# A change to a kernel

A Trainium2 kernel in raw Bass. Each change is traced through the code before it is run; then its result is given, and at the end why.

## The inputs

From the reference program:

~~~python
kernel_name = 'mk_gnn_resnorm_d2_gnn_r64_693cf9'
~~~

The reference program's inputs, by name, type and shape:

~~~text
x: float32 [100000, 64]
src: int32 [50000]
dst: int32 [50000]
edge_type_64: int32 [50000]
edge_weight1: float32 [50000, 1]
L0_gnn_W1l: float32 [64, 64]
L0_gnn_b1l: float32 [64]
L0_gnn_W1r: float32 [64, 64]
L0_gnn_g1: float32 [64]
L0_gnn_beta1: float32 [64]
L0_gnn_W2l: float32 [64, 64]
L0_gnn_b2l: float32 [64]
L0_gnn_W2r: float32 [64, 64]
L0_gnn_g2: float32 [64]
L0_gnn_beta2: float32 [64]
L1_gnn_basis: float32 [64, 64, 64]
L1_gnn_comp: float32 [64, 64]
L1_gnn_bias: float32 [64]
L1_gnn_res_w: float32 [64, 64]
L1_gnn_res_b: float32 [64]
L1_gnn_gamma: float32 [64]
L1_gnn_beta: float32 [64]
~~~

## The kernel

This version passes the check below. Parts that the changes do not touch are left out, as marked.

~~~python
import concourse.bass as bass
from concourse import mybir
from contextlib import ExitStack
N = 100000
E = 50000
D = 64
R = 64
B = 64
EPS = 1e-5
P = 128
TILES = -(-E // (8 * P)) * 8
LAST_TILE = E // P
LAST_ROWS = E - LAST_TILE * P
BLOCKS = 4
# ... lines 15 to 21 stand in the diff
J = 16
CH = P * J
CHUNKS = -(-N // CH)
PLAST = (N - (CHUNKS - 1) * CH) // J
assert PLAST * J == N - (CHUNKS - 1) * CH and CHUNKS == SUPERS and TILES % 8 == 0
TRASH = N
DUMP = N + 1
TROWS = CHUNKS * CH
assert TROWS >= DUMP + 2 * P
fp32 = mybir.dt.float32
bf16 = mybir.dt.bfloat16
i32 = mybir.dt.int32
ALU = mybir.AluOpType
ACT = mybir.ActivationFunctionType
AX = mybir.AxisListType
ds = bass.ds
VECS = ["b1", "g1", "be1", "b2", "g2", "be2", "bias", "res_b", "gamma", "beta"]
class Scope:
    def __init__(self, nc, tag):
        self.nc, self.tag, self.stack, self.sems = nc, tag, ExitStack(), []
    def sb(self, name, shape, dt=fp32):
        return self.stack.enter_context(self.nc.sbuf_tensor(f"{self.tag}_{name}", shape, dt))
    def ps(self, name, shape, dt=fp32):
        return self.stack.enter_context(self.nc.psum_tensor(f"{self.tag}_{name}", shape, dt))
    def sem(self, name):
        self.sems.append(self.nc.alloc_semaphore(f"{self.tag}_{name}"))
# ... lines 48 to 58 left out
def tile_rows(tensor, first, count, partitions=P, each=J):
    return tensor[ds(first, count), :].rearrange("(p j) d -> p (j d)", j=each)
def bc(ap, shape, axis):
    return ap.unsqueeze(axis).to_broadcast(shape)
class Chain:
    def __init__(self, eng, sem):
        self.eng, self.sem, self.n = eng, sem, 0
    def __call__(self, ins):
        self.n += 1
        ins.then_inc(self.sem, 1)
        self.eng.wait_ge(self.sem, self.n)
class Persistent:
    def __init__(self, s):
# ... lines 72 to 74 left out
        self.before = s.sb("before", [P, 2, 2 * P])
        self.beforeb = s.sb("beforeb", [P, P], bf16)
        self.iota_rel = s.sb("iota_rel", [P, R])
        self.iota_half = s.sb("iota_half", [P, HB])
        self.dumpcol = s.sb("dumpcol", [P, 2])
        self.srcidx = s.sb("srcidx", [P, TILES], i32)
        self.dcol = s.sb("dcol", [P, TILES])
        self.ddump = s.sb("ddump", [P, TILES])
        self.rec = s.sb("rec", [P, TILES, 4])
        self.posidx = s.sb("posidx", [P, TILES], i32)
        self.wst1 = s.sb("wst1", [P, D])
        self.wst2 = s.sb("wst2", [P, D])
        self.wblk = s.sb("wblk", [P, 4, P])
        self.gcols = s.sb("gcols", [P, 4])
        self.vecs = s.sb("vecs", [P, len(VECS), D])
        self.eps = s.sb("eps", [P, 1])
        self.inv = s.sb("inv", [P, CHUNKS * J])
        self.bnab = s.sb("bnab", [P, 2, D])
        self.zero = s.sb("zero", [P, J * (D + 1)])
        self.biases = s.sb("biases", [P, J, D])
        self.srcidx2 = s.sb("srcidx2", [P, RTILES], i32)
# ... lines 96 to 102 stand in the diff
    def __init__(self, s):
        self.onehot = s.sb("onehot", [P, TILES, R], bf16)
        self.base = s.sb("base", [P, R])
        self.pos = s.sb("pos", [P, TILES])
def setup_phase(nc, g, sort, io, dr, t1_filled):
    s = Scope(nc, "su")
    with s:
        rows_i = s.sb("rows_i", [TB, 3, BLOCKS, P], i32)
        rows_f = s.sb("rows_f", [TB, 4, BLOCKS, P])
        wnat = s.sb("wnat", [D, 5, 2 * D])
        cent = s.sb("cent", [D, D])
        comp = s.sb("comp", [R, B])
        compT = s.sb("compT", [B, R])
        basis = s.sb("basis", [B, D * D])
        wrel = s.sb("wrel", [R, D * D])
        bsum = s.sb("bsum", [P, 2])
        recpad = s.sb("recpad", [P, RTILES, 4])
        ps_edge = [s.ps(f"ps_edge{a}", [P, TILES]) for a in range(4)]
        ps_w = s.ps("ps_w", [P, 5, D])
        ps_ct = s.ps("ps_ct", [B, R])
        ps_rel = s.ps("ps_rel", [R, 512])
        ps_count = s.ps("ps_count", [P, 8, R])
        tcol = s.sb("tcol", [P, TILES])
        count = s.sb("count", [P, R])
        count_i = s.sb("count_i", [P, R], i32)
        halves_i = s.sb("halves_i", [P, R], i32)
        halves_f = s.sb("halves_f", [P, R])
        hend = s.sb("hend", [P, R])
        cmp = s.sb("cmp", [P, HB, R])
        htype = s.sb("htype", [P, HB])
        htype_i = s.sb("htype_i", [P, HB], i32)
# ... lines 134 to 150 left out
        stored = s.sem("stored")
# ... lines 152 to 157 left out
        def _(sp):
            sp.wait_ge(rows_padded, 4)
            full = 3 * TB * P
            for k, name in enumerate(["src", "dst", "edge_type_64", "edge_weight1"]):
                flat = io[name] if k < 3 else io[name].rearrange("e o -> (e o)")
                rows = rows_i[:, k] if k < 3 else rows_f[:, 3]
                sp.dma_start(rows[:, 0:3, :],
                             flat[0:full].rearrange("(b r p) -> r b p", b=3, p=P)).then_inc(edges_loaded, 16)
                rest = LAST_TILE - 3 * TB
                sp.dma_start(rows[0:rest, 3, :],
                             flat[full:full + rest * P].rearrange("(r p) -> r p", p=P)).then_inc(edges_loaded, 16)
                sp.dma_start(rows[rest:rest + 1, 3, 0:LAST_ROWS],
                             flat[full + rest * P:E].rearrange("(r p) -> r p", p=LAST_ROWS)).then_inc(edges_loaded, 16)
# ... lines 171 to 173 left out
            sp.dma_start(comp[:, :], io["L1_gnn_comp"][:, :]).then_inc(basis_loaded, 16)
            sp.dma_start(basis[:, :], io["L1_gnn_basis"].rearrange("b i o -> b (i o)")).then_inc(basis_loaded, 16)
            for k, name in enumerate(["L0_gnn_b1l", "L0_gnn_g1", "L0_gnn_beta1", "L0_gnn_b2l", "L0_gnn_g2",
                                      "L0_gnn_beta2", "L1_gnn_bias", "L1_gnn_res_b", "L1_gnn_gamma",
                                      "L1_gnn_beta"]):
                sp.dma_start(g.vecs[:, k, :],
                             io[name].unsqueeze(0).to_broadcast([P, D])).then_inc(vectors_loaded, 16)
            for k, name in enumerate(["L0_gnn_g1", "L0_gnn_beta1", "L0_gnn_g2", "L0_gnn_beta2"]):
                for h in range(2):
                    sp.dma_start(g.gcols[h * D:(h + 1) * D, k:k + 1], io[name].unsqueeze(1)).then_inc(stored, 16)
            sp.wait_ge(recpad_set, 2)
            sp.dma_start(dr["recs"].rearrange("(p t) f -> p (t f)", p=P),
                         recpad[:, :, :].rearrange("p t f -> p (t f)")).then_inc(stored, 16)
            sp.wait_ge(rows_converted, 1)
# ... lines 188 to 198 stand in the diff
            step(nc.gpsimd.memset(g.ident[:, :], 0.0))
            step(nc.gpsimd.affine_select(out=g.ident[:, :], in_=g.ident[:, :], compare_op=ALU.not_equal, fill=1.0,
                                         base=0, pattern=[[-1, P]], channel_multiplier=1))
            step(nc.gpsimd.memset(g.before[:, :, :], 1.0))
            for i in range(2):
                nc.gpsimd.affine_select(out=g.before[:, i, :], in_=g.before[:, i, :], compare_op=ALU.is_gt, fill=0.0,
                                        base=-P * i, pattern=[[1, 2 * P]], channel_multiplier=-1)
            nc.gpsimd.iota(g.iota_rel[:, :], [[1, R]], base=0, channel_multiplier=0,
                           allow_small_or_imprecise_dtypes=True)
            nc.gpsimd.iota(g.iota_half[:, :], [[P, HB]], base=0, channel_multiplier=1,
                           allow_small_or_imprecise_dtypes=True)
            nc.gpsimd.iota(g.dumpcol[:, :], [[P, 2]], base=DUMP, channel_multiplier=1,
                           allow_small_or_imprecise_dtypes=True).then_inc(consts_made, 1)
        @block.tensor
        def _(pe):
# ... lines 214 to 227 left out
            nc.tensor.transpose(ps_ct[:, :], comp[:, :], g.ident[0:R, 0:R]).then_inc(comp_turned, 1)
# ... lines 229 to 241 left out
        def _(act):
            act.wait_ge(zero_set, 1)
            with act.Fori(0, CHUNKS) as c:
                act.dma_start(tile_rows(dr["t1"], c * CH, CH), g.zero[:, :]).then_inc(t1_filled, 16)
            act.wait_ge(comp_turned, 1)
            nc.scalar.copy(compT[:, :], ps_ct[:, :]).then_inc(comp_copied, 1)
            for k in range(8):
                act.wait_ge(rel_made, k + 1)
                nc.scalar.copy(wrel[:, k * 512:(k + 1) * 512], ps_rel[:, :]).then_inc(rel_copied, 1)
        @block.vector
        def _(dve):
            step = Chain(dve, dve_steps)
            nc.vector.memset(g.zero[:, :], 0.0).then_inc(zero_set, 1)
            for k, pad in enumerate([0, TRASH, R]):
# ... lines 256 to 263 left out
            step(nc.vector.memset(g.wblk[:, :, :], 0.0))
            step(nc.vector.memset(g.rec[:, :, 3:4], 0.0))
# ... lines 266 to 268 left out
            nc.vector.tensor_scalar(cent[:, :], g.ident[0:D, 0:D], -1.0 / D, None, ALU.add).then_inc(centering_made, 1)
            for h in range(2):
                half = slice(h * D, (h + 1) * D)
                nc.vector.tensor_scalar(g.wblk[half, 3, half], g.ident[half, half], -1.0 / D, None, ALU.add)
            nc.vector.tensor_copy(g.beforeb[:, :], g.before[:, 0, 0:P])
            dve.wait_ge(vectors_loaded, 160)
            for j, name in enumerate(["b1", "b2"]):
                step(nc.vector.tensor_reduce(bsum[:, j:j + 1], g.vec(name), AX.X, ALU.add))
                step(nc.vector.tensor_scalar(bsum[:, j:j + 1], bsum[:, j:j + 1], -1.0 / D, None, ALU.mult))
                step(nc.vector.tensor_scalar(g.vec(name), g.vec(name), bsum[:, j:j + 1], None, ALU.add))
            dve.wait_ge(columns_made, 1)
            nc.vector.tensor_copy(g.srcidx[:, :], ps_edge[0][:, :])
            step(nc.vector.tensor_copy(g.dcol[:, :], ps_edge[1][:, :]))
            step(nc.vector.tensor_copy(tcol[:, :], ps_edge[2][:, :]))
            for q in range(4):
                t = slice(q * TB, (q + 1) * TB)
                nc.vector.tensor_tensor(sort.onehot[:, t, :], bc(g.iota_rel[:, :], [P, TB, R], 1),
                                        bc(tcol[:, t], [P, TB, R], 2), ALU.is_equal).then_inc(onehot_made, 1)
            for f, a in enumerate([0, 1, 3]):
                nc.vector.tensor_copy(g.rec[:, :, f], ps_edge[a][:, :])
            nc.vector.tensor_tensor(g.ddump[:, :].rearrange("p (g j) -> p g j", j=2),
                                    bc(g.dumpcol[:, :], [P, TILES // 2, 2], 1),
                                    g.dcol[:, :].rearrange("p (g j) -> p g j", j=2), ALU.subtract)
            dve.wait_ge(weights_turned, 1)
            nc.vector.tensor_copy(g.wst1[:, :], ps_w[:, 0, :])
            nc.vector.tensor_copy(g.wst2[:, :], ps_w[:, 1, :])
            for k in range(3):
                for h in range(2):
                    nc.vector.tensor_copy(g.wblk[h * D:(h + 1) * D, k, h * D:(h + 1) * D],
                                          ps_w[h * D:(h + 1) * D, 2 + k, :])
            nc.vector.tensor_copy(g.biases[:, :, :], bc(g.vec("bias"), [P, J, D], 1))
            dve.wait_ge(counted, 1)
# ... lines 301 to 307 stand in the diff
            step(nc.vector.tensor_tensor(cmp[:, :, :], bc(g.iota_half[:, :], [P, HB, R], 2),
                                         bc(hend[:, :], [P, HB, R], 1), ALU.is_ge))
            step(nc.vector.tensor_reduce(htype[:, :], cmp[:, :, :], AX.X, ALU.add))
            nc.vector.tensor_scalar(htype_i[:, :], htype[:, :], float(R - 1), float(D), ALU.min,
                                    ALU.mult).then_inc(types_made, 1)
def edge_phase(nc, g, tag, x, dst_rows, srcidx, dcol, ddump, table, width, wst, lin_out, wblk, lin_bias, supers,
               wcol=None, wrel=None, sort=None, table_filled=None, fill=None, x0=None, xc_out=None):
    s = Scope(nc, tag)
    relation = wrel is not None
    degree = width > D
    with s:
        XD = 0 if relation else D
        xg = s.sb("xg", [P, 4, 2, D + 2 * XD])
        xb = s.sb("xb", [P, 2, 2, P]) if relation else None
        gidx = s.sb("gidx", [P, 4, 2], i32)
        sidx = s.sb("sidx", [P, 4, 2], i32)
        first = s.sb("first", [P, 4, 2])
        drow = s.sb("drow", [P, 4, 2 * P])
        same = s.sb("same", [P, 4, 2, 2 * P])
        dup = s.sb("dup", [P, 4, 2, 2 * P], bf16)
        Z = 2 if relation else 1
        zs = s.sb("zs", [P, 2, Z, 2 * P])
        outs = s.sb("outs", [P, 4, 2, width])
        wslot = s.sb("wslot", [P, 4, 2, D]) if relation else None
# ... lines 332 to 336 left out
        if sort:
            work = s.sb("work", [P, 4, R])
            pos_i = s.sb("pos_i", [P, TILES], i32)
            tile_i = s.sb("tile_i", [P, TILES], i32)
            slot_i = s.sb("slot_i", [P, TILES], i32)
# ... lines 342 to 344 left out
        ps_r = s.ps("ps_r", [P, 5, R])
        ps_t = s.ps("ps_t", [P, 512])
        ps_l = s.ps("ps_l", [P, 512])
        drow_loaded = [s.sem(f"drow_loaded{q}") for q in range(4)]
        gathered = [s.sem(f"gathered{q}") for q in range(4)]
        w_loaded = [s.sem(f"w_loaded{q}") for q in range(4)] if relation else None
# ... lines 351 to 353 left out
        select_ready = s.sem("select_ready")
# ... lines 355 to 358 left out
        spread = s.sem("spread") if relation else z_ready
# ... lines 360 to 373 left out
        xc_scaled, xc_ready, xc_stored = s.sem("xc_scaled"), s.sem("xc_ready"), s.sem("xc_stored")
        block = s.block()
        last_super = supers - 1
        def over_supers(eng, body):
            cuts = sorted({0, 1, CHUNKS - 2, CHUNKS - 1, CHUNKS, CHUNKS + 1, last_super, supers})
            for a, b in zip(cuts, cuts[1:]):
                if b > supers:
                    break
                if b - a == 1:
                    body(a, a)
                else:
                    with eng.Fori(a, b) as c:
                        body(c, a)
        def parts(at):
# ... lines 388 to 416 stand in the diff
                        sp.dma_start(tile_rows(fill[0], c * CH, CH), fill[1]).then_inc(filled, 16)
            over_supers(sp, body)
            if fill is not None:
                sp.wait_ge(filled, 16 * CHUNKS)
        @block.gpsimd
        def _(pool):
            def gather(c, q, used):
                grp = 4 * c + q
                pool.wait_ge(gidx_ready, grp + 1)
                if used:
                    pool.wait_ge(spread, grp - 3)
                else:
                    pool.wait_ge(xg_zeroed, 1)
                pool.sem_inc(pool_tick, 1)
# ... lines 431 to 438 left out
            def body(c, at):
                for q in range(4):
                    if q < 1:
                        gather(c, q + 3, at > 0)
                    elif at < last_super:
                        gather(c + 1, q - 1, True)
                    grp = 4 * c + q
                    pool.wait_ge(sidx_ready, grp + 1)
                    pool.wait_ge(out_copied, grp + 1)
                    if at > 0 or q > 0:
                        pool.wait_ge(scattered, 32 * grp)
                    pool.sem_inc(pool_tick, 1)
                    for j in range(2):
                        pool.indirect_dma_start(out=table[:, :],
                                                out_offset=bass.IndirectOffsetOnAxis(ap=sidx[:, q, j:j + 1], axis=0),
                                                in_=outs[:, q, j, :], in_offset=None,
                                                compute_op=ALU.add).then_inc(scattered, 16)
# ... lines 456 to 458 left out
        def _(dve):
            nc.vector.memset((xb if relation else xg)[:, :, :, :], 0.0).then_inc(xg_zeroed, 1)
            def stage_gather(c, q, used):
                grp = 4 * c + q
                if used:
                    dve.wait_ge(gathered[q], 32 * c)
                nc.vector.tensor_copy(gidx[:, q, :], srcidx[:, ds(2 * grp, 2)]).then_inc(gidx_ready, 1)
            def select(c, q, used):
                grp = 4 * c + q
                dve.wait_ge(drow_loaded[q], 16 * (c + 1))
                if used:
                    dve.wait_ge(z_ready, grp - 3)
                for i in range(2):
                    col = ds(2 * grp + i, 1)
                    if wcol is None:
                        nc.vector.tensor_scalar(same[:, q, i, :], drow[:, q, :], dcol[:, col], None, ALU.is_equal)
                    else:
                        nc.vector.tensor_scalar(same[:, q, i, :], drow[:, q, :], dcol[:, col], wcol[:, col],
                                                ALU.is_equal, ALU.mult)
                for i in range(2):
                    col = ds(2 * grp + i, 1)
                    last = nc.vector.scalar_tensor_tensor(dup[:, q, i, :], drow[:, q, :], dcol[:, col],
                                                          g.before[:, i, :], ALU.is_equal, ALU.mult)
                last.then_inc(select_ready, 1)
            def place(c, h):
# ... lines 484 to 487 left out
                nc.vector.tensor_tensor(work[:, :, :], ps_r[:, 0:4, :], bc(sort.base[:, :], [P, 4, R], 1),
                                        ALU.add).then_inc(summed, 1)
                dve.wait_ge(summed, b + 1)
                nc.vector.tensor_tensor(sort.base[:, :], sort.base[:, :], ps_r[:, 4, :],
                                        ALU.add).then_inc(rank_used, 1)
                nc.vector.tensor_tensor(work[:, :, :], work[:, :, :], sort.onehot[:, ds(4 * b, 4), :],
                                        ALU.mult).then_inc(masked, 1)
                dve.wait_ge(masked, b + 1)
                nc.vector.tensor_reduce(sort.pos[:, ds(4 * b, 4)], work[:, :, :], AX.X, ALU.add).then_inc(placed, 1)
            def centre_sum(c, at):
# ... lines 498 to 501 left out
                nc.vector.tensor_tensor(xr[0:n, :], xr[0:n, :], xf[0:n, :, :].rearrange("p a b -> p (a b)"),
                                        ALU.add).then_inc(xc_summed, 1)
                dve.wait_ge(xc_summed, c + 1)
                nc.vector.tensor_reduce(xmean[0:n, :], x3, AX.X, ALU.add).then_inc(xc_meaned, 1)
# ... lines 506 to 512 left out
            def body(c, at):
                for q in range(4):
                    if q < 1:
                        stage_gather(c, q + 3, at > 0)
                    elif at < last_super:
# ... lines 518 to 520 left out
                    elif at < last_super:
                        select(c + 1, 0, True)
                    grp = 4 * c + q
                    cols = ds(2 * grp, 2)
                    dve.wait_ge(dups_counted, grp + 1)
                    nc.vector.scalar_tensor_tensor(first[:, q, :], ps_d[:, :], 1.0,
                                                   ddump[:, cols], ALU.min, ALU.mult).then_inc(dups_read, 1)
                    dve.wait_ge(dups_read, grp + 1)
                    if at > 0:
                        dve.wait_ge(scattered, 32 * (grp - 3))
                    nc.vector.tensor_tensor(sidx[:, q, :], first[:, q, :], dcol[:, cols],
                                            ALU.add).then_inc(sidx_ready, 1)
# ... lines 533 to 536 left out
                    if parts(at) and q >= 2:
# ... lines 538 to 541 left out
                        nc.vector.tensor_tensor(
                            lf[0:n, h * 512:(h + 1) * 512].rearrange("p (j d) -> p j d", d=D),
                            ps_l[0:n, :].rearrange("p (j d) -> p j d", d=D),
                            bc(lin_bias[0:n, :], [n, 8, D], 1), ALU.add).then_inc(lin_done, 1)
            over_supers(dve, body)
            if sort:
                dve.wait_ge(placed, 2 * SUPERS)
                step = Chain(dve, last_steps)
                step(nc.vector.tensor_copy(pos_i[:, :], sort.pos[:, :]))
                step(nc.vector.tensor_scalar(tile_i[:, :], pos_i[:, :], 7, None, ALU.arith_shift_right))
                step(nc.vector.tensor_scalar(slot_i[:, :], pos_i[:, :], P - 1, None, ALU.bitwise_and))
                nc.vector.scalar_tensor_tensor(g.posidx[:, :], slot_i[:, :], float(RTILES), tile_i[:, :], ALU.mult,
                                               ALU.add)
        @block.tensor
        def _(pe):
            def rank(c, h):
# ... lines 558 to 560 left out
                nc.tensor.matmul(ps_r[:, 0:4, :], g.beforeb[:, :], sort.onehot[:, ds(4 * b, 4), :],
                                 start=True, stop=False)
                for k in range(1, 4):
                    nc.tensor.matmul(ps_r[:, k:4, :], g.onesb[:, :], sort.onehot[:, ds(4 * b, 4 - k), :],
                                     start=False, stop=(k == 3))
                for k in range(4):
                    last = nc.tensor.matmul(ps_r[:, 4, :], g.onesb[:, :], sort.onehot[:, ds(4 * b + k, 1), :],
                                            start=(k == 0), stop=(k == 3))
                last.then_inc(ranked, 1)
            def body(c, at):
                for q in range(4):
                    grp, a = 4 * c + q, q % 2
# ... lines 573 to 575 left out
                    pe.wait_ge(select_ready, grp + 1)
                    if at > 0 or q > 0:
                        pe.wait_ge(dups_read, grp)
# ... lines 579 to 584 left out
                    if ready:
                        pe.wait_ge(out_copied, grp - 1)
# ... lines 587 to 592 left out
                    if relation:
                        pe.wait_ge(spread, grp + 1)
                    else:
                        pe.wait_ge(gathered[q], 32 * (c + 1))
                    if ready:
                        pe.wait_ge(z_copied, grp - 1)
                    for i in range(2):
                        last = nc.tensor.matmul(ps_z[a][:, i if relation else 0, :],
                                                xb[:, a, i, :] if relation else xg[:, q, i, (1 - i) * D:(3 - i) * D],
                                                same[:, q, i, :], start=(relation or i == 0),
                                                stop=(relation or i == 1))
# ... lines 604 to 608 left out
                        if at > 0 or q > 0:
                            pe.wait_ge(turned_copied, 2 * c + q)
                        for k in range(4):
                            last = nc.tensor.transpose(ps_t[:, k * n:(k + 1) * n], xf[0:n, 4 * q + k, :],
                                                       g.ident[0:n, 0:n])
                        last.then_inc(turned, 1)
                    if n and q >= 2:
                        h = q - 2
                        pe.wait_ge(turned_copied, 2 * c + h + 1)
                        if at > 0 or h > 0:
                            pe.wait_ge(lin_done, 2 * c + h)
                        for k in range(4):
                            last = nc.tensor.matmul(ps_l[0:n, k * P:(k + 1) * P], xt[:, h, k * n:(k + 1) * n],
                                                    wblk, start=True, stop=True)
# ... lines 623 to 629 stand in the diff
                                                    zs[:, a, i, j * P:(j + 1) * P],
                                                    wslot[:, q, i, :] if relation else wst[:, :],
                                                    start=(i == 0), stop=(i == Z - 1))
                    last.then_inc(out_ready, 1)
            over_supers(pe, body)
        @block.scalar
        def _(act):
            def spread_rows(c, q, old):
                grp, a = 4 * c + q, q % 2
                act.wait_ge(gathered[q], 32 * (c + 1))
                act.wait_ge(xg_zeroed, 1)
                if old:
                    act.wait_ge(z_ready, grp - 1)
                for h in range(2):
                    rows = slice(h * HALF, (h + 1) * HALF)
                    last = nc.scalar.copy(xb[rows, a, :, h * D:(h + 1) * D], xg[rows, q, :, :])
                last.then_inc(spread, 1)
            def load_rows(c, at):
                n = parts(at)
                act.dma_start(xf[0:n, :, :].rearrange("p a b -> p (a b)"), chunk(x, c, at)).then_inc(xf_loaded, 16)
            def load_other(c, at):
                act.dma_start(xr[0:parts(at), :], chunk(x0, c, at)).then_inc(xr_loaded, 16)
            load_rows(0, 0)
            if x0 is not None:
                load_other(0, 0)
            if relation:
                spread_rows(0, 0, False)
            def body(c, at):
                for q in range(4):
                    grp, a = 4 * c + q, q % 2
                    if relation and q < 3:
# ... lines 661 to 668 stand in the diff
                    nc.scalar.copy(zs[:, a, :, :], ps_z[a][:, :, :]).then_inc(z_copied, 1)
                    n = parts(at)
                    if n and q < 2:
                        act.wait_ge(turned, 2 * c + q + 1)
                        if at > 0:
                            act.wait_ge(lin_ready, 2 * c + q - 1)
                        nc.scalar.copy(xt[:, q, 0:4 * n], ps_t[:, 0:4 * n]).then_inc(turned_copied, 1)
                    act.wait_ge(out_ready, grp + 1)
                    if at > 0:
                        act.wait_ge(scattered, 32 * (grp - 3))
                    nc.scalar.copy(outs[:, q, :, :].rearrange("p j w -> p (j w)"),
                                   ps_o[a][:, 0:2 * width]).then_inc(out_copied, 1)
                    if q == 0 and parts(at - 1):
                        act.wait_ge(lin_done, 2 * c)
# ... lines 683 to 695 left out
            if parts(last_super):
# ... lines 697 to 703 left out
def over_chunks(eng, stages):
    deepest = max(lag for _, lag in stages)
    def step(s, j, fixed):
        for stage, lag in stages:
            if fixed and not 0 <= s - lag < CHUNKS:
                continue
            n = PLAST if fixed and s - lag == CHUNKS - 1 else P
            stage(s - lag, (j - lag) % DEEP, n, s - lag if fixed else PEEL)
    for t in range(PEEL):
        step(t, t % DEEP, True)
    with eng.Fori(PEEL // DEEP, (CHUNKS - 1) // DEEP) as k:
        for j in range(DEEP):
            step(DEEP * k + j, j, False)
    for t in range(CHUNKS - 1, CHUNKS + deepest):
        step(t, t % DEEP, True)
def wide(ap, n, row=D):
    return ap[0:n, :].rearrange("p (j d) -> p j d", d=row)
class RecordScatter:
    def __init__(self, nc, g, s, table, first_tile):
        self.nc, self.g, self.table, self.first_tile = nc, g, table, first_tile
        self.idx = s.sb("rec_idx", [P, DEEP, 4], i32)
# ... lines 725 to 731 left out
    def stage(self, eng):
        def run(c, j, n, age):
            if age >= DEEP:
                eng.wait_ge(self.landed[j], self.done(c, j))
            cols = ds(4 * c + self.first_tile, 4)
# ... lines 737 to 741 left out
    def scatter(self, pool):
        def run(c, j, n, age):
            pool.wait_ge(self.staged, c + 1)
            pool.sem_inc(self.tick, 1)
            for k in self.tiles(c):
                rows = P
                if isinstance(c, int) and self.first_tile + 4 * c + k == LAST_TILE:
                    rows = LAST_ROWS
                pool.indirect_dma_start(out=self.table[:, :],
                                        out_offset=bass.IndirectOffsetOnAxis(ap=self.idx[0:rows, j, k:k + 1], axis=0),
                                        in_=self.val[0:rows, j, k, :], in_offset=None).then_inc(self.landed[j], 16)
# ... lines 753 to 757 left out
def norm_phase1(nc, g, table, lin, h_out, recs):
    s = Scope(nc, "n1")
    with s:
# ... lines 761 to 771 left out
        rec = RecordScatter(nc, g, s, recs, 0)
        loaded = [s.sem(f"loaded{j}") for j in range(DEEP)]
        stored = [s.sem(f"stored{j}") for j in range(DEEP)]
# ... lines 775 to 780 left out
        def _(sp):
            def load(c, j, n, age):
                if age >= DEEP:
                    sp.wait_ge(summed, c - DEEP + 1)
                sp.dma_start(tin[0:n, j, :], tile_rows(table, c * CH, n * J)).then_inc(loaded[j], 16)
                sp.dma_start(rin[0:n, j, :], tile_rows(lin, c * CH, n * J)).then_inc(loaded[j], 16)
            def store(c, j, n, age):
                sp.wait_ge(h_ready, c + 1)
                sp.dma_start(tile_rows(h_out, c * CH, n * J), out[0:n, j, :]).then_inc(stored[j], 16)
            over_chunks(sp, [(load, 0), (store, 6)])
            for j in range(DEEP):
                sp.wait_ge(stored[j], 16 * len(range(j, CHUNKS, DEEP)))
        @block.vector
        def _(dve):
# ... lines 795 to 798 left out
            def invert(c, j, n, age):
                dve.wait_ge(d1, c + 1)
                nc.vector.reciprocal(g.inv[0:n, ds(c * J, J)], deg[0:n, j, :]).then_inc(inverted, 1)
            def divide(c, j, n, age):
# ... lines 803 to 805 left out
                nc.vector.tensor_tensor(wide(a[:, j, :], n), wide(tin[:, j, :], n, D + 1)[:, :, 0:D],
                                        bc(g.inv[0:n, ds(c * J, J)], [n, J, D], 2), ALU.mult).then_inc(divided, 1)
            def add_lin(c, j, n, age):
                dve.wait_ge(divided, c + 1)
                nc.vector.tensor_tensor(a[0:n, j, :], a[0:n, j, :], rin[0:n, j, :], ALU.add).then_inc(summed, 1)
            def variance(c, j, n, age):
                dve.wait_ge(squared, c + 1)
                nc.vector.tensor_reduce(var[0:n, j, :], wide(sq[:, j % 2, :], n), AX.X, ALU.add).then_inc(reduced, 1)
# ... lines 814 to 823 left out
        def _(pe):
# ... lines 825 to 841 left out
        def _(act):
# ... lines 843 to 857 left out
            def copy_out(c, j, n, age):
                act.wait_ge(back, c + 1)
                if age >= DEEP:
                    act.wait_ge(stored[j], full(c, j, 16) - 16)
# ... lines 862 to 865 left out
        def _(pool):
# ... lines 867 to 870 left out
def norm_phase2(nc, g, table, lin, xc, x1_out, recs):
    s = Scope(nc, "n2")
    with s:
# ... lines 874 to 886 left out
        rec = RecordScatter(nc, g, s, recs, 4 * CHUNKS)
        loaded = [s.sem(f"loaded{j}") for j in range(DEEP)]
        x_loaded = [s.sem(f"x_loaded{j}") for j in range(DEEP)]
        stored = [s.sem(f"stored{j}") for j in range(DEEP)]
# ... lines 891 to 897 left out
        def _(sp):
            def load(c, j, n, age):
                if age >= DEEP:
                    sp.wait_ge(summed, c - DEEP + 1)
                sp.dma_start(tin[0:n, j, :], tile_rows(table, c * CH, n * J)).then_inc(loaded[j], 16)
# ... lines 903 to 907 left out
            def store(c, j, n, age):
                sp.wait_ge(out_ready, c + 1)
                sp.dma_start(tile_rows(x1_out, c * CH, n * J), out[0:n, j, :]).then_inc(stored[j], 16)
            over_chunks(sp, [(load, 0), (load_x, 1), (store, 8)])
            for j in range(DEEP):
                sp.wait_ge(stored[j], 16 * len(range(j, CHUNKS, DEEP)))
        @block.gpsimd
        def _(pool):
            def add_lin(c, j, n, age):
                pool.wait_ge(divided, c + 1)
                nc.gpsimd.tensor_tensor(a[0:n, j, :], a[0:n, j, :], rin[0:n, j, :], ALU.add).then_inc(summed, 1)
# ... lines 919 to 921 left out
        def _(dve):
            def divide(c, j, n, age):
# ... lines 924 to 926 left out
                nc.vector.tensor_tensor(wide(a[:, j, :], n), wide(tin[:, j, :], n),
                                        bc(g.inv[0:n, ds(c * J, J)], [n, J, D], 2), ALU.mult).then_inc(divided, 1)
            def variance(c, j, n, age):
                dve.wait_ge(squared, c + 1)
                nc.vector.tensor_reduce(var[0:n, j, :], wide(sq[:, j % 2, :], n), AX.X, ALU.add).then_inc(reduced, 1)
# ... lines 932 to 938 left out
            def join(c, j, n, age):
                dve.wait_ge(back, c + 1)
                dve.wait_ge(x_loaded[j], full(c, j, 16))
                if age >= DEEP:
                    dve.wait_ge(stored[j], full(c, j, 16) - 16)
                nc.vector.tensor_tensor(out[0:n, j, :].rearrange("p (k b) -> p k b", b=P), ps_h[j % 2][0:n, :, :],
                                        xin[0:n, j, :].rearrange("p (k b) -> p k b", b=P),
                                        ALU.add).then_inc(joined, 1)
            def variance2(c, j, n, age):
                dve.wait_ge(squared2, c + 1)
                nc.vector.tensor_reduce(var2[0:n, j, :], wide(sq2[:, j % 2, :], n), AX.X,
                                        ALU.add).then_inc(reduced2, 1)
# ... lines 951 to 960 left out
        def _(pe):
# ... lines 962 to 979 left out
        def _(act):
# ... lines 981 to 988 left out
                                     scale=1.0 / D).then_inc(rooted, 1)
            def clip(c, j, n, age):
                act.wait_ge(turned, c + 1)
                if age >= 2:
                    act.wait_ge(back, c - 1)
                nc.scalar.activation(ht[:, j % 2, :, 0:n], ps_t[j % 2][:, :, 0:n], ACT.Relu, bias=g.gcols[:, 3:4],
                                     scale=g.gcols[:, 2:3]).then_inc(clipped, 1)
            def square2(c, j, n, age):
                act.wait_ge(joined, c + 1)
                if age >= 2:
                    act.wait_ge(reduced2, c - 1)
                nc.scalar.activation(sq2[0:n, j % 2, :], out[0:n, j, :], ACT.Square).then_inc(squared2, 1)
            def root2(c, j, n, age):
                act.wait_ge(reduced2, c + 1)
# ... lines 1003 to 1012 stand in the diff
        loaded, turned, copied, stored = s.sem("loaded"), s.sem("turned"), s.sem("copied"), s.sem("stored")
        steps = s.sem("steps")
        block = s.block()
        @block.sync
# ... lines 1017 to 1024 stand in the diff
        @block.vector
        def _(dve):
            dve.wait_ge(loaded, 16)
# ... lines 1028 to 1033 stand in the diff
                                    g.dcol2[:, :].rearrange("p (g j) -> p g j", j=2), ALU.subtract)
        @block.tensor
        def _(pe):
            pe.wait_ge(steps, 1)
            for b in range(BLOCKS):
                last = nc.tensor.transpose(ps_rows[:, b, :], g.dcol2[:, b * RTB:(b + 1) * RTB], g.ident[:, :])
            last.then_inc(turned, 1)
        @block.scalar
        def _(act):
            act.wait_ge(turned, 1)
            nc.scalar.copy(rows[:, :, :], ps_rows[:, :, :]).then_inc(copied, 1)
def stats_phase(nc, g, table, lin, y_out):
    s = Scope(nc, "st")
    with s:
# ... lines 1048 to 1054 left out
        both = s.sb("both", [P, 2, D])
# ... lines 1056 to 1061 left out
        stored = [s.sem(f"stored{j}") for j in range(DEEP)]
        cleared, clipped, y_ready, squared = s.sem("cleared"), s.sem("clipped"), s.sem("y_ready"), s.sem("squared")
        acc_added, acc2_added = s.sem("acc_added"), s.sem("acc2_added")
        folded, totalled, rooted, steps = s.sem("folded"), s.sem("totalled"), s.sem("rooted"), s.sem("steps")
# ... lines 1066 to 1068 left out
        def _(sp):
            def load(c, j, n, age):
                if age >= DEEP:
                    sp.wait_ge(y_ready, c - DEEP + 1)
                sp.dma_start(tin[0:n, j, :], tile_rows(table, c * CH, n * J)).then_inc(t_loaded[j], 16)
                sp.dma_start(rin[0:n, j, :], tile_rows(lin, c * CH, n * J)).then_inc(r_loaded[j], 16)
            def store(c, j, n, age):
                sp.wait_ge(y_ready, c + 1)
                sp.dma_start(tile_rows(y_out, c * CH, n * J), y[0:n, j, :]).then_inc(stored[j], 16)
            over_chunks(sp, [(load, 0), (store, 2)])
            for j in range(DEEP):
                sp.wait_ge(stored[j], 16 * len(range(j, CHUNKS, DEEP)))
        @block.scalar
        def _(act):
# ... lines 1083 to 1094 left out
        def _(pool):
            nc.gpsimd.memset(acc[:, :], 0.0).then_inc(acc_added, 1)
            def add(c, j, n, age):
                pool.wait_ge(y_ready, c + 1)
                pool.wait_ge(acc_added, c + 1)
                nc.gpsimd.tensor_tensor(acc[0:n, :], acc[0:n, :], y[0:n, j, :], ALU.add).then_inc(acc_added, 1)
            over_chunks(pool, [(add, 1)])
        @block.vector
        def _(dve):
            nc.vector.memset(acc2[:, :], 0.0).then_inc(acc2_added, 1)
            def make_y(c, j, n, age):
                dve.wait_ge(t_loaded[j], full(c, j, 16))
                dve.wait_ge(clipped, c + 1)
                if age >= DEEP:
                    dve.wait_ge(stored[j], full(c, j, 16) - 16)
                    dve.wait_ge(acc_added, c - DEEP + 2)
                    dve.wait_ge(squared, c - DEEP + 1)
                nc.vector.scalar_tensor_tensor(y[0:n, j, :], tin[0:n, j, :], 0.0, rin[0:n, j, :], ALU.max,
                                               ALU.add).then_inc(y_ready, 1)
            def add_squares(c, j, n, age):
                dve.wait_ge(squared, c + 1)
                dve.wait_ge(acc2_added, c + 1)
                nc.vector.tensor_tensor(acc2[0:n, :], acc2[0:n, :], sq[0:n, j, :], ALU.add).then_inc(acc2_added, 1)
            over_chunks(dve, [(make_y, 0), (add_squares, 2)])
            step = Chain(dve, steps)
            dve.wait_ge(acc_added, CHUNKS + 1)
            dve.wait_ge(acc2_added, CHUNKS + 1)
            nc.vector.tensor_reduce(both[:, 0, :], acc[:, :].rearrange("p (j d) -> p d j", d=D), AX.X, ALU.add)
            nc.vector.tensor_reduce(both[:, 1, :], acc2[:, :].rearrange("p (j d) -> p d j", d=D), AX.X,
                                    ALU.add).then_inc(folded, 1)
            dve.wait_ge(totalled, 1)
            step(nc.vector.tensor_scalar(mean[:, :], ps_sum[:, 0, :], 1.0 / N, None, ALU.mult))
            step(nc.vector.tensor_tensor(m2[:, :], mean[:, :], mean[:, :], ALU.mult))
# ... lines 1128 to 1130 left out
            step(nc.vector.reciprocal(m2[:, :], var[:, :]))
            step(nc.vector.tensor_tensor(g.bnab[:, 0, :], g.vec("gamma"), m2[:, :], ALU.mult))
            step(nc.vector.tensor_tensor(mean[:, :], mean[:, :], g.bnab[:, 0, :], ALU.mult))
            nc.vector.tensor_tensor(g.bnab[:, 1, :], g.vec("beta"), mean[:, :], ALU.subtract)
        @block.tensor
        def _(pe):
            pe.wait_ge(folded, 1)
            nc.tensor.matmul(ps_sum[:, :, :], g.onesf[:, :], both[:, :, :], start=True, stop=True).then_inc(totalled, 1)
def final_phase(nc, g, x1, y, out_dram):
    s = Scope(nc, "fi")
    with s:
# ... lines 1142 to 1144 left out
        at = s.sb("at", [P, 2, J // 2, P])
# ... lines 1146 to 1152 left out
        stored = [s.sem(f"stored{j}") for j in range(DEEP)]
# ... lines 1154 to 1159 left out
        def _(sp):
# ... lines 1161 to 1165 left out
            def store(c, j, n, age):
                sp.wait_ge(out_ready, c + 1)
                sp.dma_start(tile_rows(out_dram, c * CH, n * J), out[0:n, j, :]).then_inc(stored[j], 16)
            over_chunks(sp, [(load, 0), (store, 5)])
            for j in range(DEEP):
                sp.wait_ge(stored[j], 16 * len(range(j, CHUNKS, DEEP)))
        @block.gpsimd
        def _(pool):
            def gain(c, j, n, age):
# ... lines 1175 to 1178 left out
                nc.gpsimd.tensor_tensor(a3, a3, bc(g.bnab[0:n, 1, :], [n, J, D], 1), ALU.add).then_inc(shifted, 1)
            over_chunks(pool, [(gain, 0)])
        @block.vector
        def _(dve):
            def join(c, j, n, age):
                dve.wait_ge(x_loaded[j], full(c, j, 16))
                dve.wait_ge(shifted, c + 1)
                nc.vector.tensor_tensor(a[0:n, j, :], a[0:n, j, :], xin[0:n, j, :], ALU.add).then_inc(joined, 1)
            def variance(c, j, n, age):
                dve.wait_ge(squared, c + 1)
                nc.vector.tensor_reduce(var[0:n, j, :], wide(sq[:, j % 2, :], n), AX.X, ALU.add).then_inc(reduced, 1)
# ... lines 1190 to 1192 left out
            def scale(c, j, n, age):
                dve.wait_ge(rsigma, c + 1)
                if age >= DEEP:
                    dve.wait_ge(stored[j], full(c, j, 16) - 16)
# ... lines 1197 to 1201 left out
        def _(pe):
# ... lines 1203 to 1220 left out
        def _(act):
# ... lines 1222 to 1227 left out
                act.wait_ge(centred, c + 1)
                if age >= 2:
                    act.wait_ge(reduced, c - 1)
                nc.scalar.activation(sq[0:n, j % 2, :].rearrange("p (k b) -> p k b", b=P), ps_c[j % 2][0:n, :, :],
                                     ACT.Square).then_inc(squared, 1)
            def root(c, j, n, age):
                act.wait_ge(reduced, c + 1)
                nc.scalar.activation(var[0:n, j, :], var[0:n, j, :], ACT.Sqrt, bias=g.eps[0:n, :],
                                     scale=1.0 / D).then_inc(rooted, 1)
            over_chunks(act, [(root, 3), (square, 2), (copy_turned, 1)])
def gnn_kernel(nc, io, out):
    def table(name, shape, dt=fp32):
        return nc.dram_tensor(name, shape, dt).ap()
    dr = {"t1": table("sums1", [TROWS, D + 1]), "t2": table("sums2", [TROWS, D]), "t3": table("sums3", [TROWS, D]),
# ... lines 1242 to 1248 stand in the diff
        g = Persistent(top)
        t1_filled = top.sem("t1_filled")
        mid = Scope(nc, "m")
        with mid:
            sort = Sort(mid)
            setup_phase(nc, g, sort, io, dr, t1_filled)
            edge_phase(nc, g, "e1", io["x"], dr["dst1"], g.srcidx, g.dcol, g.ddump, dr["t1"], D + 1, g.wst1,
                       dr["lin1"], g.wblk[:, 0, :], g.vec("b1"), SUPERS, sort=sort, table_filled=t1_filled,
                       fill=(dr["t2"], g.zero[:, 0:J * D]))
        norm_phase1(nc, g, dr["t1"], dr["lin1"], dr["h1"], dr["recs"])
        edge_phase(nc, g, "e2", dr["h1"], dr["dst1"], g.srcidx, g.dcol, g.ddump, dr["t2"], D, g.wst2,
                   dr["lin2"], g.wblk[:, 1, :], g.vec("b2"), SUPERS,
                   fill=(dr["t3"], g.biases[:, :, :].rearrange("p j d -> p (j d)")), x0=io["x"], xc_out=dr["xc"])
        norm_phase2(nc, g, dr["t2"], dr["lin2"], dr["xc"], dr["x1"], dr["recs"])
        reload_phase(nc, g, dr["recs"], dr["dst2"], dr["htype"])
        edge_phase(nc, g, "e3", dr["x1"], dr["dst2"], g.srcidx2, g.dcol2, g.ddump2, dr["t3"], D, None,
                   dr["lin3"], g.wblk[:, 2, :], g.vec("res_b"), RSUPERS, wcol=g.wcol2, wrel=dr["wrel"])
        stats_phase(nc, g, dr["t3"], dr["lin3"], dr["y"])
        final_phase(nc, g, dr["x1"], dr["y"], out)
_INS = ["x", "src", "dst", "edge_type_64", "edge_weight1", "L0_gnn_W1l", "L0_gnn_b1l", "L0_gnn_W1r", "L0_gnn_g1",
# ... lines 1269 to 1285 left out
~~~

## The check

Each version is built for the chip and then run in the instruction-level simulator with its race detector on. The run must end, and the outputs must be finite and agree with the reference within bounds. A version can fail by a data race, a semaphore race, a deadlock, NaN or inf, wrong values, a read of memory that it has not written, or a refusal by the build. The simulator fills memory that was never written with NaN and refuses most reads of bytes that still belong to an earlier tile. The race detector takes semaphore waits and drains, with what follows from them, as order. Queue order serves between TensorE's matmuls and transposes, except in the row-tile case below; on another engine it does not order a compute instruction's write after an earlier compute instruction's read, whatever the distance. It also counts as data races, when nothing orders them, two engines on one PSUM bank and 32-partition quadrant, reads included; two matmuls from different row tiles of one tiling mode into one bank and quadrant; and two Pool instructions in which different Q7 cores both read or both write the same 16 partitions, the cores being counted from each operand's start partition. A wait on an engine's compute instruction covers its earlier compute instructions. Most reads of SBUF or PSUM bytes last written under another tensor's name are refused, padding included.

## Change 1, to the kernel above

~~~diff
--- before.py
+++ after.py
@@ -15,7 +15,7 @@
 TB = TILES // BLOCKS
 SUPERS = TILES // 8
 HALF = P // 2
-RTILES = -(-((E - R) // HALF + R) // 16) * 8
+RTILES = -(-(E // HALF + R) // 16) * 8
 HB = -(-2 * RTILES // P)
 RSUPERS = RTILES // 8
 RTB = RTILES // BLOCKS
@@ -96,7 +96,7 @@
         self.dcol2 = s.sb("dcol2", [P, RTILES])
         self.ddump2 = s.sb("ddump2", [P, RTILES])
         self.wcol2 = s.sb("wcol2", [P, RTILES])
-        self.htype = s.sb("htype", [1, HB * P], i32)
+        self.wrow = s.sb("wrow", [1, RTILES], i32)
     def vec(self, name):
         return self.vecs[:, VECS.index(name), :]
 class Sort:
@@ -188,11 +188,13 @@
             sp.dma_start(dr["dst1"].rearrange("(b r p) -> r b p", b=BLOCKS, p=P),
                          rows_f[:, 1]).then_inc(stored, 16)
             sp.wait_ge(rel_copied, 8)
-            sp.dma_start(dr["wrel"].rearrange("(r i) o -> r (i o)", i=D), wrel[:, :]).then_inc(stored, 16)
+            for h in range(2):
+                sp.dma_start(dr["wrel"].rearrange("(r h i) o -> h r (i o)", h=2, i=D)[h],
+                             wrel[:, :]).then_inc(stored, 16)
             sp.wait_ge(types_made, 1)
             with nc.allow_non_contiguous_dma(reason="some small words, once"):
                 sp.dma_start(dr["htype"].rearrange("(b p) -> p b", p=P), htype_i[:, :]).then_inc(stored, 16)
-            sp.wait_ge(stored, 16 * 12)
+            sp.wait_ge(stored, 16 * 13)
         @block.gpsimd
         def _(pool):
             step = Chain(pool, pool_steps)
@@ -301,7 +303,7 @@
             step(nc.vector.tensor_reduce(count[:, :], ps_count[:, :, :].rearrange("p k r -> p r k"), AX.X, ALU.add))
             step(nc.vector.tensor_scalar(count_i[:, :], count[:, :], float(HALF - 1), None, ALU.add))
             step(nc.vector.tensor_scalar(halves_i[:, :], count_i[:, :], 6, None, ALU.arith_shift_right))
-            step(nc.vector.tensor_copy(halves_f[:, :], halves_i[:, :]))
+            step(nc.vector.tensor_scalar(halves_f[:, :], halves_i[:, :], 1.0, None, ALU.max))
             step(nc.vector.tensor_tensor_scan(hend[:, :], g.onesf[:, 0:R], halves_f[:, :], 0.0, ALU.mult, ALU.add))
             step(nc.vector.tensor_tensor(sort.base[:, :], hend[:, :], halves_f[:, :], ALU.subtract))
             step(nc.vector.tensor_scalar(sort.base[:, :], sort.base[:, :], float(HALF), None, ALU.mult))
@@ -388,29 +390,29 @@
             return 0 if not 0 <= at < CHUNKS else PLAST if at == CHUNKS - 1 else P
         def chunk(tensor, c, at):
             return tile_rows(tensor, c * CH, parts(at) * J)
-        def load_select(eng, grp, q, old):
-            if old:
-                eng.wait_ge(select_ready, grp - 3)
-            src = dst_rows[ds(256 * grp, 256)].unsqueeze(0).to_broadcast([P, 256])
-            eng.dma_start(drow[:, q, :], src).then_inc(drow_loaded[q], 16)
         @block.sync
         def _(sp):
+            def load_select(grp, q, old):
+                if old:
+                    sp.wait_ge(select_ready, grp - 3)
+                src = dst_rows[ds(256 * grp, 256)].unsqueeze(0).to_broadcast([P, 256])
+                sp.dma_start(drow[:, q, :], src).then_inc(drow_loaded[q], 16)
             def load_weights(grp, q, old):
-                _, rels = nc.values_load_multi_w_load_instructions(
-                    g.htype[0:1, ds(4 * grp, 4)], engines=(mybir.EngineType.SP,), min_val=0, max_val=(R - 1) * D)
+                _, rows = nc.values_load_multi_w_load_instructions(
+                    g.wrow[0:1, ds(2 * grp, 2)], engines=(mybir.EngineType.SP,), min_val=0,
+                    max_val=2 * (R - 1) * D)
                 if old:
                     sp.wait_ge(out_ready, grp - 3)
-                for k in range(4):
-                    rows = slice(k % 2 * D, (k % 2 + 1) * D)
-                    sp.dma_start(wslot[rows, q, k // 2, :], wrel[ds(rels[k], D), :]).then_inc(w_loaded[q], 16)
-            load_select(sp, 0, 0, False)
-            load_select(sp, 1, 1, False)
+                for i in range(2):
+                    sp.dma_start(wslot[:, q, i, :], wrel[ds(rows[i], 2 * D), :]).then_inc(w_loaded[q], 16)
+            load_select(0, 0, False)
+            load_select(1, 1, False)
             if relation:
                 load_weights(0, 0, False)
             def body(c, at):
                 for q in range(4):
-                    if not relation and (at < last_super or q < 2):
-                        load_select(sp, 4 * c + q + 2, (q + 2) % 4, at > 0 or q >= 2)
+                    if at < last_super or q < 2:
+                        load_select(4 * c + q + 2, (q + 2) % 4, at > 0 or q >= 2)
                     if relation and (at < last_super or q < 3):
                         load_weights(4 * c + q + 1, (q + 1) % 4, at > 0 or q == 3)
                     if q == 1 and fill is not None and parts(at):
@@ -623,7 +625,7 @@
                         last.then_inc(lin_ready, 1)
                     pe.wait_ge(z_copied, grp + 1)
                     if relation:
-                        pe.wait_ge(w_loaded[q], 64 * (c + 1))
+                        pe.wait_ge(w_loaded[q], 32 * (c + 1))
                     for j in range(2):
                         for i in range(Z):
                             last = nc.tensor.matmul(ps_o[a][:, j * width:j * width + D],
@@ -661,8 +663,6 @@
                         spread_rows(c, q + 1, at > 0 or q >= 1)
                     elif relation and at < last_super:
                         spread_rows(c + 1, 0, True)
-                    if relation and (at < last_super or q < 2):
-                        load_select(act, 4 * c + q + 2, (q + 2) % 4, at > 0 or q >= 2)
                     act.wait_ge(z_ready, grp + 1)
                     if at > 0 or q >= 2:
                         act.wait_ge(out_ready, grp - 1)
@@ -1003,10 +1003,11 @@
                 nc.scalar.activation(var2[0:n, j, :], var2[0:n, j, :], ACT.Sqrt, bias=g.eps[0:n, :],
                                      scale=1.0 / D).then_inc(rooted2, 1)
             over_chunks(act, [(root2, 5), (root, 2), (clip, 3), (square, 1), (square2, 4)])
-def reload_phase(nc, g, recs, dst2, htype):
+def reload_phase(nc, g, recs, dst2, type_rows):
     s = Scope(nc, "re")
     with s:
         rec = s.sb("rec", [P, RTILES, 4])
+        htype = s.sb("htype", [1, RTILES, 2], i32)
         rows = s.sb("rows", [RTB, BLOCKS, P])
         ps_rows = s.ps("ps_rows", [RTB, BLOCKS, P])
         types_loaded = s.sem("types_loaded")
@@ -1017,8 +1018,8 @@
         def _(sp):
             sp.dma_start(rec[:, :, :].rearrange("p t f -> p (t f)"),
                          recs.rearrange("(p t) f -> p (t f)", p=P)).then_inc(loaded, 16)
-            sp.dma_start(g.htype[:, :], htype.unsqueeze(0)).then_inc(types_loaded, 16)
-            sp.wait_ge(types_loaded, 16)
+            sp.dma_start(htype[:, :, :].rearrange("p t h -> p (t h)"),
+                         type_rows[0:2 * RTILES].unsqueeze(0)).then_inc(types_loaded, 16)
             sp.wait_ge(copied, 1)
             sp.dma_start(dst2.rearrange("(b r p) -> r b p", b=BLOCKS, p=P), rows[:, :, :]).then_inc(stored, 16)
             sp.wait_ge(stored, 16)
@@ -1028,6 +1029,8 @@
             nc.vector.tensor_copy(g.dcol2[:, :], rec[:, :, 1]).then_inc(steps, 1)
             nc.vector.tensor_copy(g.srcidx2[:, :], rec[:, :, 0])
             nc.vector.tensor_copy(g.wcol2[:, :], rec[:, :, 2])
+            dve.wait_ge(types_loaded, 16)
+            nc.vector.tensor_tensor(g.wrow[:, :], htype[:, :, 0], htype[:, :, 1], ALU.add)
             dve.wait_ge(steps, 1)
             nc.vector.tensor_tensor(g.ddump2[:, :].rearrange("p (g j) -> p g j", j=2),
                                     bc(g.dumpcol[:, :], [P, RTILES // 2, 2], 1),
@@ -1242,7 +1245,7 @@
           "lin1": table("lin1", [N, D]), "lin2": table("lin2", [N, D]), "lin3": table("lin3", [N, D]),
           "h1": table("h1", [N, D]), "xc": table("xc", [N, D]), "x1": table("x1", [N, D]), "y": table("y", [N, D]),
           "recs": table("recs", [P * RTILES, 4]), "dst1": table("dst1", [TILES * P]),
-          "dst2": table("dst2", [RTILES * P]), "wrel": table("wrel", [R * D, D]),
+          "dst2": table("dst2", [RTILES * P]), "wrel": table("wrel", [2 * R * D, D]),
           "htype": table("htype", [HB * P], i32)}
     top = Scope(nc, "g")
     with top:
~~~

### Trace

1. The diff, in order.
- `RTILES` formula: `E // HALF + R` instead of `(E - R) // HALF + R`.
- `Persistent`: `g.htype` [1, HB*P] leaves, `g.wrow` [1, RTILES] i32 arrives.
- Setup SP: two DMAs write `dr["wrel"]`, and the `stored` wait is 13 increments.
- Setup DVE: `halves_f` is now `max(halves_i, 1.0)`.
- Edge SP: `load_select` moves to SP for the relation phase; `load_weights` loads two registers and does two 128-row DMAs.
- Edge PE: the `w_loaded[q]` wait is 32*(c+1).
- Edge ACT: its `load_select` is removed.
- Reload: a local `htype` [1, RTILES, 2], a DMA into it, a DVE wait on `types_loaded` and an add into `g.wrow`.
- `gnn_kernel`: `wrel` is [2*R*D, D].

2. Sizes. Old: (50000-64)//64+64 = 844, and ceil(844/16)*8 = 424. New: 781+64 = 845, again 53*8 = 424. So RTILES 424, RTB 106, HB 7, RSUPERS 53. Is there room for the halves now? A relation of c > 0 edges takes at most (c+63)/64 halves, an empty one takes 1, so the sum is at most 50000/64+64, floored to 845. There are 848 halves.

3. The weight window. `htype_i` holds min(count of hend <= half, 63)*64, so entry 2t+h is 64 times the type of half h of tile t. The sum is (t_lo+t_hi)*64. The DRAM view `"(r h i) o -> h r (i o)"` puts W_r at rows 128r..128r+63 and again at 128r+64..128r+127. For t_lo = t_hi = r the start is 128r: W_r, W_r. For t_hi = r+1 the start is 128r+64: second copy of W_r, then first copy of W_{r+1}. Both are right.

4. Can neighbouring halves differ by 2 or more? An empty relation would do that, giving the window of a middle type. `nc.vector.tensor_scalar(halves_f[:, :], halves_i[:, :], 1.0, None, ALU.max)` gives each relation at least one half, so `hend` is strictly increasing and a step is 0 or 1. Halves past the end clamp to 63, and the last real relation is also 63. The same `halves_f` feeds `sort.base`, so positions agree with types. An empty relation's half holds what `recpad` put in `recs`, as does the unused rest of any half; the fill values of `recpad` are in left-out lines, but its DMA writes all P*RTILES records.

5. Operand legality of that max: int32 SBUF in, fp32 SBUF out, immediate fp32. The Trainium skill's Vector page has integers converted to fp32, exact below 2^24. It sits in the `step` chain, so its completion is waited on before the scan.

6. The `wrel` store. Each `[h]` view is [64, 4096] with row step 8192 elements, against SBUF `wrel[:, :]` [64, 4096]. Both follow `sp.wait_ge(rel_copied, 8)`. Destinations are disjoint, and together they cover 8192 rows. Increment count on `stored`: 8 for gcols, 1 recs, 1 dst1, 2 wrel, 1 htype = 13, matching `16 * 13`. No partial count is waited on in the printed lines, so completion at phase end covers all of them.

7. Reload. The DMA brings `type_rows[0:848]` into [1, 848]. The DRAM tensor has 896 words, written from all of `htype_i` [128, 7] in setup and awaited. SP no longer waits for `types_loaded`; who does? `dve.wait_ge(types_loaded, 16)` stands right before the add. One DMA, full 16, so the bytes have landed. The add reads `htype[:, :, 0]` and `[:, :, 1]`, both [1, 424] with step 2, and writes 424 words; the largest value is 8064, exact. Both inputs and the output start in partition 0. Its DVE neighbours write other tensors, and the following `ddump2` reads only `dcol2`, covered by `steps`.

8. `g.wrow` is then read by SP in the next phase. There is no printed semaphore from that add. Scope's exit code is left out. The printed kernel uses the same edge elsewhere: `g.bnab[:, 1, :]`, written last by DVE with no increment in `stats_phase`, is read by Pool in `final_phase`; the passing race check therefore shows that the block boundary orders DVE writes before other engines' reads. A register load on SP comes after that boundary too.

9. Register loads. At grp 0: `ds(0, 2)`. Middle, c=20, q=1: grp argument 82, words 164..165, tiles 164 and 165, i.e. tiles i=0,1 of group 82. Last, c=52, q=2: grp 211, words 422..423 of 424. `max_val` 2*63*64 = 8064, and 8064+128 = 8192 equals the table's rows, so the bound holds exactly. Two values per load replace four.

10. `wslot[:, q, i, :]` is 128 partitions by 64 fp32. Formerly k = 2i+h wrote rows h*64 of slot i; now partitions 0-63 take the first 64 rows of the window and 64-127 the second. `xb` puts half h in columns h*D, so z partitions h*64.. meet W of half h. All of the slot is written before it is read.

11. Counts on `w_loaded[q]`: two DMAs, 32 per use, PE waits 32*(c+1). Could increments of a later use fill in? The reload of slot q for group grp waits `out_ready >= grp-3`, and PE produced that value only after its own wait on the previous full 32. No overlap of uses, and the same wait orders the overwrite after the matmuls that read `wslot`.

12. `load_select` on SP. Prologue: groups 0 and 1. c=0: q=0 loads group 2 slot 2, q=1 group 3 slot 3, neither waiting; q=2 loads group 4 slot 0 after `select_ready >= 1`, q=3 group 5 after >= 2. At c=20, q=0: group 82 slot 2 after `select_ready >= 79`, which is select of group 78, the slot's former user. c=52: q=0,1 load 210 and 211, then none. Each group is loaded once; the ACT issue is gone, so `drow_loaded[q]` still gains 16 per use.

13. Can the merged SP queue lock up? At iteration g SP waits `select_ready >= g-1`, then `out_ready >= g-2`. DVE at group g needs select(g+1), whose drow is issued at SP iteration g-1, after iteration g-2 demanded only `out_ready >= g-4`, the output of group g-5. That output needs DVE work and scatters of far earlier groups, not drow of g+1. PE's output of group g needs weights issued at iteration g-1, which demands `out_ready >= g-3` and `select_ready >= g-2`, again past groups. Every wait points backward, so no cycle forms. The removed ACT instruction carried only a `select_ready` wait, which its remaining instructions do not use for `drow`.

14. Space: the persistent part shrinks by 3584-1696 bytes per partition; reload gains 3392 in a phase with few tensors. PSUM is untouched. No printed use of `g.htype` remains.

15. Weighing: the riskiest new access is the 128-row window `wrel[ds(rows[i], 2 * D), :]`. Values are closed by the `ALU.max` line, bounds by 8064+128 = 8192, and order by the `out_ready` and 32*(c+1) waits. The `g.wrow` handover rests on the phase boundary. No fault was found, so the forecast is a pass, with a small remainder for the unseen lines.

Verdict before the run: it passes the check (chance of passing: 91 in 100).

### Result

The version was refused by the build.

~~~text
AssertionError: integer add on dt.int32: both inputs are broadcast or strided along the free dim; the exact integer add streams one of them contiguously — copy one to a contiguous tile first
  line 1286, in kernel: gnn_kernel(nc, io, out)
  line 1266, in gnn_kernel: reload_phase(nc, g, dr["recs"], dr["dst2"], dr["htype"])
  line 1026, in reload_phase: @block.vector
  line 1033, in _: nc.vector.tensor_tensor(g.wrow[:, :], htype[:, :, 0], htype[:, :, 1], ALU.add)
~~~

## Trying a fix

The build refuses line 1033, `nc.vector.tensor_tensor(g.wrow[:, :], htype[:, :, 0], htype[:, :, 1], ALU.add)`, which the change added. All three operands are int32, so the message treats it as an exact integer add, which must stream one input contiguously. The tile is [1, RTILES, 2], so each input takes every second word, and neither is contiguous. Step 7 saw the step of 2 but judged only exactness. A repair needs the same sums without two strided inputs to that add. A contiguous copy would need another tile and wait. Sums reach only 8064, far below 2^24, so the fp32 form already used on int32 for `g.posidx`, `scalar_tensor_tensor` with `ALU.mult` then `ALU.add`, is exact and enough. No other printed `tensor_tensor` adds int32 tensors.

~~~diff
--- before.py
+++ after.py
@@ -1031,5 +1031,5 @@
             nc.vector.tensor_copy(g.wcol2[:, :], rec[:, :, 2])
             dve.wait_ge(types_loaded, 16)
-            nc.vector.tensor_tensor(g.wrow[:, :], htype[:, :, 0], htype[:, :, 1], ALU.add)
+            nc.vector.scalar_tensor_tensor(g.wrow[:, :], htype[:, :, 0], 1.0, htype[:, :, 1], ALU.mult, ALU.add)
             dve.wait_ge(steps, 1)
             nc.vector.tensor_tensor(g.ddump2[:, :].rearrange("p (g j) -> p g j", j=2),
~~~

Multiplying by 1.0 and adding in fp32 gives exact multiples of 64 up to 8064, written back as int32 like `g.posidx`. No semaphore count, wait or tile changes, and the `types_loaded` wait still precedes the read. The remaining risks are a similar stride rule for this instruction, and a fault in edge phase `e3`, which the build had not reached: the two-word register load or the 128-row window. Both look sound in the trace. Chance of passing: 87 in 100.

The patched version passed the check.

The run confirms that the fp32 form builds and passes, edge phase `e3` included; the patched version was not run on a chip. It cures the fault for the check, adds no wait and gives up only the exact integer add, which values up to 8064 do not need. Two wordings fail: "would need another tile", since contiguous `g.wrow` could hold the copy, and "judged only exactness", since step 7 also weighed start partitions and order.

## Why change 1 failed

The rule that decides the case comes from the build's message: a Vector `tensor_tensor` add on int32 is a separate, exact operation, and it wants at least one input contiguous along the free dimension. Small values do not lift the rule, because it turns on dtype and layout. Before the change no such add was made on the relation offsets: SP loaded the relation offsets into registers straight from `g.htype`.

On a chip. The build refuses this version, so no program exists and nothing reaches a chip.

The trace in hindsight. Step 7 went wrong. It set down that the add reads "`htype[:, :, 0]` and `[:, :, 1]`, both [1, 424] with step 2", which is exactly the refused property, and then closed the instruction on values, start partitions and the `types_loaded` wait. That an int32 add accepts the same layouts as an fp32 one was assumed without a check. The step also says that the `ddump2` subtraction reads only `dcol2`; it reads `g.dumpcol` as well, which the setup phase wrote, and the refusal does not turn on that slip.

The declaration `[1, RTILES, 2], i32`, together with `g.wrow` as i32, shows before the run the dtype and the layout; with the builder's rule, that closes the case. "Exact" was argued from the size 8064, as for an fp32 add. The patched version makes that argument fit, because its add is an fp32 one.

Steps 3, 9 and 11, on the weight window, its bounds and the `w_loaded[q]` counts, hold. The patched version keeps the rest of the change.

To carry over. When a change adds a Vector `tensor_tensor` add whose operands are all int32, check the free-dimension step of both inputs: this builder wants at least one of them contiguous, however small the values are.
